# A change to a kernel

A Trainium2 kernel in raw Bass. Each change is traced through the code before it is run; then its result is given, and at the end why.

## The inputs

The reference program's inputs, by name, type and shape:

~~~text
x: float32 [4, 512, 512]
fside_BxSxS_0: float32 [4, 512, 512]
cond_512: float32 [4, 128]
L0_cond_w: float32 [512]
L0_cond_u: float32 [512]
L0_attn_Wq: float32 [512, 512]
L0_attn_Wk: float32 [512, 512]
L0_attn_Wv: float32 [512, 512]
L0_attn_Wg: float32 [512, 512]
L0_attn_Wo: float32 [512, 512]
L0_attn_gamma: float32 [512]
L0_attn_beta: float32 [512]
L0_cond2_w: float32 [512]
L0_cond2_u: float32 [512]
L0_ffn_gate_weight: float32 [16, 512]
L0_ffn_e_score_correction_bias: float32 [16]
L0_ffn_gate_proj: float32 [16, 352, 512]
L0_ffn_up_proj: float32 [16, 352, 512]
L0_ffn_down_proj: float32 [16, 512, 352]
L0_ffn_shared_gate_w: float32 [704, 512]
L0_ffn_shared_up_w: float32 [704, 512]
L0_ffn_shared_down_w: float32 [512, 704]
L1_cond_w: float32 [512]
L1_cond_u: float32 [512]
L1_attn_W_in: float32 [2192, 512]
L1_attn_W_theta: float32 [32, 512]
L1_attn_W_lambda: float32 [16, 512]
L1_attn_W_out: float32 [512, 1024]
L1_attn_B_bias: float32 [1, 64]
L1_attn_C_bias: float32 [1, 64]
L1_attn_A_log: float32 [16]
L1_attn_D_param: float32 [16]
L1_attn_dt_bias: float32 [16]
L1_cond2_w: float32 [512]
L1_cond2_u: float32 [512]
L1_ffn_gate_w: float32 [2048, 512]
L1_ffn_up_w: float32 [2048, 512]
L1_ffn_down_w: float32 [512, 2048]
~~~

## The kernel

This version passes the check below. Parts that the changes do not touch are left out, as marked.

~~~python
from contextlib import ExitStack
import concourse.bass as bass
from concourse import mybir
import numpy as np
F32 = mybir.dt.float32
F32R = mybir.dt.float32r
BF16 = mybir.dt.bfloat16
U32 = mybir.dt.uint32
ALU = mybir.AluOpType
ACT = mybir.ActivationFunctionType
AX = mybir.AxisListType
P = 128
NB, T, D = 4, 512, 512
NC = D // P
NT = T // P
# ... lines 16 to 21 stand in the diff
GUW, DW = 2 * NC * P, D
TOPK = 6
SLOTS = 256
NTL = (NB * T * TOPK + NE * (SLOTS - 1)) // SLOTS
CAP = NB * T
# ... lines 27 to 37 left out
    def __init__(self, sem, per, unit=1, before=0):
        self.sem, self.per, self.unit, self.before = sem, per, unit, before
    def at(self, b, k):
        return (b * self.per + k + self.before) * self.unit
def constant_table():
    parts = {}
    eye = np.eye(P)
    parts["ident"] = eye
    parts["ones"] = np.ones((P, P))
    parts["avg_d"] = np.full((P, P), 1.0 / D)
    parts["shift"] = np.eye(P, k=1)
# ... lines 49 to 58 stand in the diff
        rope[m, m + SN // 2] = 1.0
    parts["rope"] = rope
    parts["avg_n"] = np.full((P, SN), 1.0 / SN)
    parts["avg_h"] = np.full((P, SN), 1.0 / SH)
    parts["tri"] = np.triu(np.ones((P, P)))
    parts["low16"] = np.tile(np.tril(np.ones((NE, NE)), -1).reshape(1, -1), (P, 1))
    parts["low4"] = np.tile(np.tril(np.ones((4, 4)), -1).reshape(1, -1), (P, 1))
    expert = np.arange(NE)
    parts["ebase"] = np.tile(expert * CAP - 1.0, (P, 1))
    parts["eidx"] = np.tile(expert, (P, 1))
    parts["cidx"] = np.tile(np.arange(TOPK), (P, 1))
    parts["jidx"] = np.tile(np.arange(NTL), (P, 1))
    parts["tokid"] = np.arange(NB * NT) * P + np.arange(P)[:, None]
    parts["eps"] = np.tile(np.array([[1e-5, 1.1920929e-07, 1.0, 0.0]]), (P, 1))
    at, n = {}, 0
    for k, v in parts.items():
        at[k] = (n, v.shape[1])
        n += v.shape[1]
    return at, np.concatenate(list(parts.values()), 1).astype(np.float32)
def value_selectors():
    selv = np.zeros((P, GK, HPC, GK), np.float32)
    for h in range(HPC):
        for v in range(GK):
            selv[h * GK + v, v, h, :] = 1.0
    return selv.reshape(P, -1)
def expert_rows():
    sel = np.zeros((3, NE, NE * EI), np.float32)
    for e in range(NE):
        sel[:, e, e * EI:(e + 1) * EI] = 1.0
    return sel.reshape(3 * NE, -1)
# ... lines 89 to 94 stand in the diff
    d_gu = nc.dram_tensor("scratch_gu", [NE, P, 2 * NC, EI], F32, kind="Internal").ap()
    d_ids = nc.dram_tensor("scratch_ids", [NE * CAP, 1], U, kind="Internal").ap()
    d_y = nc.dram_tensor("scratch_y", [NTL * SLOTS, D], F32, kind="Internal").ap()
    ctx = ExitStack()
    with ctx:
        def sb(name, cols, parts=P):
            return ctx.enter_context(nc.sbuf_tensor("sb_" + name, [parts, cols], F32))
        def ev(name, per, unit=1, before=0):
            return Event(ctx.enter_context(nc.semaphore(name)), per, unit, before)
        def series(name, steps, once=False):
            sem = ctx.enter_context(nc.semaphore(name))
            return [Event(sem, 0 if once else steps, 1, i) for i in range(steps)]
        banks = [ctx.enter_context(nc.psum_tensor(f"bank{i}", [P, 512], F32)) for i in range(8)]
        def bank(i, rows=P):
            return banks[i][0:rows, :]
        passed = ctx.enter_context(nc.semaphore("passed"))
        def hold(eng):
            eng.sem_inc(passed, 1)
        const = sb("const", ctab.shape[1])
        def cst(name, rows=P):
            a, n = cat[name]
            return const[0:rows, a:a + n]
        eps_ln, eps_rms, one = (const[:, cat["eps"][0] + i:cat["eps"][0] + i + 1] for i in range(3))
        xT = sb("xT", NC * T)
        hT = sb("hT", NC * T)
# ... lines 120 to 122 left out
        def carve(n, parts=P):
            pos[0] += n
            return small[0:parts, pos[0] - n:pos[0]]
        wu = carve(LAYERS * 2 * NC)
# ... lines 127 to 133 left out
        gb = carve(2 * NC)
        gate_bias = carve(NE)
        comb = carve(NT * NE)
        gwT = carve(NC * NE)
# ... lines 138 to 153 left out
        NTK = NT * TOPK
# ... lines 155 to 159 left out
        tile_tab = comb.bitcast(U), gwT.bitcast(U)
        WCOLS = 17408
        work = sb("work", WCOLS)
        def w(a, n, parts=P):
            assert a + n <= WCOLS, (a, n)
            return work[0:parts, a:a + n]
# ... lines 166 to 176 stand in the diff
        setup_pe, wo_beta = series("setup_pe", 2, once=True)
        setup_act, wo_scaled = series("setup_act", 2, once=True)
# ... lines 179 to 198 left out
        prep_a = ev("prep_a", 0)
        prep_q = ev("prep_q", 0)
# ... lines 201 to 217 stand in the diff
        h1_ready, m_mask, m_slot = series("row_dve", 3)
        ln_cent = ev("ln_cent", NC)
# ... lines 220 to 298 left out
        def ch(ap, c):
            return ap[:, c * T:(c + 1) * T]
        def r3(ap, n):
            return ap.rearrange("p (a n) -> p a n", n=n)
# ... lines 303 to 324 stand in the diff
        zeros = inter[1][:, 0:NE * CAP // P]
        ekp, eup = (R[2][:, i * 1024:(i + 1) * 1024] for i in range(2))
        nf2, nb2 = (R[3][:, i * 1024:(i + 1) * 1024] for i in range(2))
        fmin_e, fmin_u = small2[:, 4 * T:5 * T], w(16896, T)
        fch = [big[:, 11264 + s * T:11264 + (s + 1) * T] for s in range(2)]
        egu = [w(a, 2 * NC * EC * P).rearrange("p (a o) -> p a o", o=EC * P) for a in (10240, 0, 3584)]
        edn = [w(a, EC * D) for a in (13312, 6656, 8192)]
        hg = [r3(big[:, a:a + 2 * D], D) for a in (768, 9408)]
        yo = [w(14848 + s * 1024, 1024) for s in range(2)]
        xt = [r3(xT[:, s * 1024:(s + 1) * 1024], SLOTS) for s in range(2)]
        einter = [hT[:, s * 768:(s + 1) * 768] for s in range(2)]
        esg = big[:, 0:768]
        NIN, NQV = 4, 3
# ... lines 338 to 406 left out
        block = ctx.enter_context(nc.Block())
# ... lines 408 to 419 stand in the diff
                    sp.wait_ge(r_done.sem, r_done.at(m - 2, 1))
                sp.dma_start(fch[m % 2], A["fT"][b][c]).then_inc(ld_f[m % 2].sem, 16)
            def lay_out(e):
                n = 0
                while n < EI:
                    t, at = divmod(ST * P + e * EI + n, P)
                    k = min(P - at, EI - n)
                    src = A["moe_w"][t][:, 0:GUW].rearrange("p (a o) -> p a o", o=P)[:, :, at:at + k]
                    sp.dma_start(d_gu[e][:, :, n:n + k], src).then_inc(relaid.sem, 16)
                    n += k
            pieces = sum((ST * P + (e + 1) * EI - 1) // P - (ST * P + e * EI) // P + 1 for e in range(NE))
# ... lines 431 to 441 stand in the diff
                b, _, c = pair_of(m)
                sp.wait_ge(r_done.sem, r_done.at(m, 1))
                for g in range(2):
                    sp.dma_start(d_r[b, g][:, c, :], ch(R[g], c)).then_inc(st_r[m % 2].sem, 16)
            def load_prep(i):
                if i >= NIN:
                    sp.wait_ge(prep_q.sem, i - NIN + 1)
                sp.dma_start(pin[i % NIN], A["w_fq"][i] if i < NFQ else A["w_mx"][i - NFQ])\
                  .then_inc(prep_ld[i % NIN].sem, 16)
            def store_prep(i):
                s = i % 2
                sp.wait_ge(prep_c.sem, i + 1)
                if i < NFQ:
                    dst = scratch_fq[i // 4][:, :, (i % 4) * P:(i % 4 + 1) * P]
                else:
                    k = i - NFQ
                    dst = scratch_mx[k // 12][(k // 4) % 3][:, :, (k % 4) * P:(k % 4 + 1) * P]
                sp.dma_start(dst, r3(pt_[s], P)).then_inc(prep_st[s].sem, 16)
# ... lines 460 to 488 left out
            for b in range(NB):
                if b + 1 < NB:
                    if b:
                        sp.wait_ge(st_x1.sem, st_x1.at(b - 1, 1))
                    sp.dma_start(r3(X1[(b + 1) % 2], T), A["xT"][b + 1]).then_inc(ld_x.sem, 16)
                m0 = NC * (b + 1)
# ... lines 495 to 503 stand in the diff
                    sp.dma_start(d_h[b * T + t * P:b * T + (t + 1) * P, :], hrow[t % 2])\
# ... lines 505 to 551 left out
            for b in range(NB):
# ... lines 553 to 564 left out
                for ib in range(FB):
# ... lines 566 to 568 left out
                    elif ib == 1:
# ... lines 570 to 577 left out
            sp.dma_start(out[NB - 1], r3(X2[(NB - 1) % 2][:, :], T)).then_inc(stored.sem, 16)
# ... lines 579 to 641 stand in the diff
                for k in range(NC):
                    pe.wait_ge(ln_cent.sem, ln_cent.at(b, k + 1))
                    for oc in range(NC):
                        mm = pe.matmul(bank(OB[oc]), wo[:, k, oc * P:(oc + 1) * P], ch(yT, k),
# ... lines 646 to 648 left out
                    if k == 0:
                        for q in range(NC):
                            pe.wait_ge(ln_sq.sem, ln_sq.at(b, q + 1))
                            mm = pe.matmul(bank(6), cst("avg_d"), ch(ysq, q), start=(q == 0), stop=(q == NC - 1))
                        mm.then_inc(ln_var.sem, 1)
            def route_and_share(b):
# ... lines 655 to 675 left out
                for j in range(ST):
                    for which, event, free in ((0, m_gate, m_silu), (1, m_up, m_prod)):
                        if j:
                            pe.wait_ge(free.sem, free.at(b, j))
                        for k in range(NC):
                            a = (which * NC + k) * P
                            mm = pe.matmul(bank(4 + which), shw[j][:, a:a + P], ch(h1, k),
                                           start=(k == 0), stop=(k == NC - 1))
                        mm.then_inc(event.sem, 1)
                    if j == 1:
                        pe.wait_ge(m_mask.sem, m_mask.at(b, 1))
                        pe.matmul(bank(7)[:, 64:128], cst("tri"), rk[:, 448:512], start=True, stop=True)
                        pe.matmul(bank(7)[:, 128:192], cst("ones"), rk[:, 448:512], start=True, stop=True)\
                          .then_inc(m_pref.sem, 1)
# ... lines 690 to 706 stand in the diff
                for c in range(NC):
# ... lines 708 to 711 left out
            def expert_x(j):
                pe.wait_ge(e_rows[j % 2].sem, 32 * (j // 2 + 1))
                for s in range(2):
                    if j:
                        pe.wait_ge(e_xt.sem, e_xt.at(j - 1, s + 1))
                    for c in range(NC):
                        mm = pe.transpose(bank(XB[s])[:, c * P:(c + 1) * P], hg[j % 2][:, s, c * P:(c + 1) * P], idn)
# ... lines 719 to 776 left out
            for b in range(NB):
# ... lines 778 to 788 left out
                for i in range(NT * 4):
                    k, m = i // 4, (2, 3, 0, 1)[i % 4]
                    if i == 2:
# ... lines 792 to 797 left out
                        pe.matmul(bank(5, SN), cst("avg_h", SH), dtt, start=True, stop=True).then_inc(s_dtavg.sem, 1)
# ... lines 799 to 973 left out
        def ratio_exps(act, m, second):
# ... lines 975 to 977 left out
            else:
                act.wait_ge(r_min.sem, r_min.at(m, 1))
                act.activation(ekp[:, T:2 * T], fmin_e, ACT.Exp)
                act.activation(eup[:, T:2 * T], fmin_u, ACT.Exp).then_inc(r_exp.sem, 1)
        @block.scalar
        def _(act):
# ... lines 984 to 990 stand in the diff
            act.activation(dec0, dec0, ACT.Exp, scale=-1.0).then_inc(setup_act.sem, 1)
# ... lines 992 to 998 stand in the diff
                for n in steps:
                    if n % 3 == 0:
# ... lines 1001 to 1033 stand in the diff
                act.wait_ge(ln_var.sem, ln_var.at(b, 1))
                act.activation(sdv, bank(6), ACT.Sqrt, bias=eps_ln).then_inc(ln_sd.sem, 1)
                for c in range(NC):
                    act.wait_ge(x1a.sem, x1a.at(b, c + 1))
                    act.activation(ch(h1, c), ch(X1[b % 2], c), ACT.Sigmoid).then_inc(sig1.sem, 1)
                act.wait_ge(m_logit.sem, m_logit.at(b, 1))
                act.activation(comb, bank(7)[:, 0:NT * NE], ACT.Sigmoid).then_inc(m_score.sem, 1)
                for t in range(NT):
# ... lines 1042 to 1044 left out
                    act.activation(hrow[t % 2], bank(4 + t % 2), ACT.Copy).then_inc(m_hrow.sem, 1)
# ... lines 1046 to 1074 left out
            def expert_y(j):
                for s in range(2):
# ... lines 1077 to 1081 left out
                    act.activation(yo[j % 2][:, s * D:(s + 1) * D], bank(s), ACT.Copy).then_inc(e_y.sem, 1)
            expert_xt(0)
            for j in range(NTL):
# ... lines 1085 to 1097 left out
                for i in prep_tiles(j - 1):
# ... lines 1099 to 1101 left out
                    act.activation(pt_[i % 2], bank(7), ACT.Copy).then_inc(prep_c.sem, 1)
# ... lines 1103 to 1105 left out
            def sigmoid2(b, k):
                act.wait_ge(x2_ready.sem, x2_ready.at(b, k + 1))
                act.activation(tile_of(hT, k), tile_of(X2[b % 2], k), ACT.Sigmoid).then_inc(sig2.sem, 1)
            for k in range(NT):
                sigmoid2(0, k)
            for b in range(NB):
                act.wait_ge(s_proj.sem, s_proj.at(b, 1))
                act.activation(vt, bank(2)[64:64 + SH, :], ACT.Copy).then_inc(s_raw.sem, 1)
# ... lines 1114 to 1117 left out
                act.activation(lamt, bank(2)[96:96 + SH, :], ACT.Sigmoid).then_inc(s_th.sem, 1)
# ... lines 1119 to 1148 left out
                def normalise(k):
                    act.wait_ge(s_yr.sem, s_yr.at(b, k + 1))
                    act.activation(Yt[k % 2], Yt[k % 2], ACT.Copy, scale=ss[:, 2:3]).then_inc(s_yn.sem, 1)
# ... lines 1152 to 1156 left out
                for k in range(NT):
# ... lines 1158 to 1168 left out
                    act.activation(ss[:, 1:2], ss[:, 0:1], ACT.Sqrt, bias=eps_rms, scale=1.0 / DI).then_inc(s_yss.sem, 1)
                normalise(NT - 1)
                y_evacuate(NT - 1)
                for k in range(NT):
                    act.wait_ge(x3_ready.sem, x3_ready.at(b, k + 1))
                    act.activation(tile_of(hT, k), tile_of(X2[b % 2], k), ACT.Sigmoid).then_inc(sig3.sem, 1)
                for i in range(FB * NT + 1):
                    if b + 1 < NB and i >= 8 and i % 2 == 0 and i < 16:
                        sigmoid2(b + 1, (i - 8) // 2)
                    if i < NT:
                        act.wait_ge(f_tq.sem, f_tq.at(b, i + 1))
                        act.activation(xqT[:, :, i * P:(i + 1) * P], r3(bank(6), P), ACT.Copy).then_inc(f_xT.sem, 1)
# ... lines 1181 to 1185 left out
                    if i:
# ... lines 1187 to 1189 left out
                            act.wait_ge(f_down.sem, f_down.at(b, ib - 1))
                        act.activation(hqT[ib % 2][:, :, t * P:(t + 1) * P], r3(bank(6), P), ACT.Copy)\
# ... lines 1192 to 1210 stand in the diff
                for i in range(NTK):
                    tk = b * NT + i // TOPK
# ... lines 1213 to 1216 left out
            for j in range(NTL):
# ... lines 1218 to 1220 left out
                elif j:
# ... lines 1222 to 1269 left out
        def _(dve):
            tt, ts, stt = dve.tensor_tensor, dve.tensor_scalar, dve.scalar_tensor_tensor
            def bcast(ap, n):
                return ap.unsqueeze(2).to_broadcast([ap.shape[0], ap.shape[1], n])
# ... lines 1274 to 1311 left out
            def ratio_step(r):
# ... lines 1313 to 1316 left out
                if step % 3 == 0:
                    done = r_exp if step == 0 else r_exp2
                    dve.wait_ge(done.sem, done.at(m, 1))
# ... lines 1320 to 1323 left out
                    for a in range(2):
                        src = ekp[:, a * T:(a + 1) * T]
# ... lines 1326 to 1352 left out
            def gate0(b):
                for c in range(NC):
                    dve.wait_ge(sig0.sem, sig0.at(b, c + 1))
                    q = tt(ch(hT, c), ch(hT, c), ch(R[0], c), ALU.mult)
                q.then_inc(h0_ready.sem, 1)
            ratio_start(0)
            for r in range(24):
                if r == 21:
# ... lines 1361 to 1382 stand in the diff
                dve.wait_ge(ln_sd.sem, ln_sd.at(b, 1))
# ... lines 1384 to 1386 left out
                for oc in range(NC):
                    dve.wait_ge(o_done.sem, o_done.at(b, oc + 1))
                    tt(ch(ysq, oc), bank(OB[oc]), sdv, ALU.mult)
                    dve.drain()
                    stt(out=ch(x, oc), in0=ch(ysq, oc), scalar=wob[:, oc:oc + 1], in1=ch(x, oc),
# ... lines 1392 to 1397 left out
            def route(b):
                sc = comb
                sfc, pr, grp, gcm, grk = rk[:, 64:128], rk[:, 128:224], rk[:, 224:240], rk[:, 240:304], rk[:, 304:320]
                gcm2, rnk, wsum, mask = rk[:, 320:384], rk[:, 384:448], rk[:, 512:520], rk[:, 448:512]
# ... lines 1402 to 1412 left out
                def ranks(val, n, c1, c2, low, rank):
                    v3 = r3(val, n)
                    others = v3.unsqueeze(2).to_broadcast([P, NT, n, n])
                    own = v3.unsqueeze(3).to_broadcast([P, NT, n, n])
# ... lines 1417 to 1433 left out
                ts(mask, rnk, TOPK - 0.5, None, ALU.is_lt).then_inc(m_mask.sem, 1)
# ... lines 1435 to 1457 left out
            def place(b):
# ... lines 1459 to 1469 left out
                dst = sel_slot[:, b * NTK:(b + 1) * NTK]
# ... lines 1471 to 1474 left out
                dve.tensor_copy(slot_u[b % 2], dst).then_inc(m_slot.sem, 1)
                dve.drain()
            def tile_tables():
# ... lines 1478 to 1505 left out
                NALL = NB * NTK
                dims = [P, NALL, NE]
                own, off, phys = rk[:, 1024:1024 + NALL * NE], rk[:, 512:512 + NALL], rk[:, 640:640 + NALL]
# ... lines 1509 to 1520 left out
            def pads(i):
                dve.memset(egu[i][:, :, EI:EC * P], 0.0)
                dve.memset(edn[i][:, 2 * D:3 * D], 0.0).then_inc(e_pad[i].sem, 1)
            for b in range(NB):
# ... lines 1525 to 1547 left out
                for oc in range(NC):
                    tt(ch(x, oc), ch(x, oc), bank(oc), ALU.add).then_inc(x1b.sem, 1)
# ... lines 1550 to 1557 left out
            def block_scales(i):
                dve.wait_ge(prep_ld[i % NIN].sem, 16 * (i // NIN + 1))
                src, amx = pin[i % NIN], pamx[i % NQV]
# ... lines 1561 to 1574 left out
            def round_blocks(i):
                v, m, amx = pv[i % NQV], pm[i % NQV], pamx[i % NQV]
                dve.wait_ge(prep_a.sem, i + 1)
                if i < NFQ:
# ... lines 1579 to 1582 left out
                    stt(out=r3(pq[i % 2], P), in0=r3(v, P), scalar=MAGIC, in1=bcast(amx[:, 4:8], P),
                        op0=ALU.subtract, op1=ALU.mult).then_inc(prep_q.sem, 1)
                else:
# ... lines 1586 to 1592 left out
                    tt(r3(pq[i % 2], QB), r3(v, QB), bcast(amx[:, 16:32], QB), ALU.mult).then_inc(prep_q.sem, 1)
# ... lines 1594 to 1610 left out
            def weigh(b, k):
# ... lines 1612 to 1623 left out
                dve.sem_inc(y_sum.sem, 1)
# ... lines 1625 to 1629 left out
            def gate2(b, k):
# ... lines 1631 to 1633 left out
                tt(tile_of(hT, k), tile_of(hT, k), tile_of(R[2], k), ALU.mult).then_inc(h2_ready.sem, 1)
# ... lines 1635 to 1641 left out
            for b in range(NB):
# ... lines 1643 to 1645 left out
                stt(out=nab, in0=vt, scalar=-1.0, in1=vt, op0=ALU.mult, op1=ALU.min).then_inc(s_v.sem, 1)
# ... lines 1647 to 1708 left out
                tt(r3(dend, SH), r3(csl, SH), tm[:, :, 2, :], ALU.subtract).then_inc(s_tmc.sem, 1)
# ... lines 1710 to 1717 left out
                for k in range(NT):
                    def differences(g):
# ... lines 1720 to 1722 left out
                        tt(r3(Md[:, g % 2, :], P), r3(bank(5 + g % 2), P),
                           bcast(tm[:, k, 2, g * 4:(g + 1) * 4], P), ALU.subtract).then_inc(s_diff.sem, 1)
# ... lines 1725 to 1775 left out
                for k in range(NT):
# ... lines 1777 to 1781 left out
                    tt(tile_of(hT, k), tile_of(hT, k), tile_of(R[3], k), ALU.mult).then_inc(h_tile.sem, 1)
# ... lines 1783 to 1811 left out
                for oc in range(NC):
                    x = ch(X2[b % 2], oc)
                    tt(x, x, bank(oc), ALU.add).then_inc(x4_ready.sem, 1)
# ... lines 1815 to 1860 left out
def kernel(**inputs):
# ... lines 1862 to 1865 left out
    A = {k: nc.dram_tensor(k, list(v.shape), F32, kind="ExternalInput").ap() for k, v in arrays.items()}
# ... lines 1867 to 1872 left out
~~~

## The check

Each version is built for the chip and then run in the instruction-level simulator with its race detector on. The run must end, and the outputs must be finite and agree with the reference within bounds. A version can fail by a data race, a semaphore race, a deadlock, NaN or inf, wrong values, a read of memory that it has not written, or a refusal by the build. The simulator fills memory that was never written with NaN and refuses most reads of bytes that still belong to an earlier tile.

## Change 1, to the kernel above

~~~diff
--- before.py
+++ after.py
@@ -16,6 +16,7 @@
 LAYERS = 4
 GH, GK = 16, 32
 HPC = P // GK
+NL, NLM = 7, 4
 NE, EI, NSH = 16, 352, 2
 ST = -(-NSH * EI // P)
 MT = ST + NE * EI // P
@@ -49,10 +50,12 @@
     edge = np.zeros((P, P))
     edge[P - 1, 0] = 1.0
     parts["edge"] = edge
-    red = np.zeros((P, 15, HPC))
-    for h in range(HPC):
-        red[h * GK:(h + 1) * GK, 7, h] = 1.0
-    parts["red"] = red.reshape(P, -1)
+    head = np.arange(P) // GK
+    parts["own_head"] = (head[:, None] == head).astype(np.float32)
+    for i in range(NLM):
+        row, at, size = np.arange(P), np.arange(P // 2), 1 << i
+        parts[f"pairs{i}"] = ((row[:, None] // (2 * size) == at // size) &
+                              (row[:, None] % (2 * size) < size)).astype(np.float32)
     rope = np.zeros((P, SN))
     for m in range(SN // 2):
         rope[m + SN // 2, m] = -1.0
@@ -89,6 +92,8 @@
 def build(nc, A, out, scratch_fq, scratch_mx):
     cat, ctab = constant_table()
     U = mybir.dt.uint32
+    d_wo = nc.dram_tensor("scratch_wo", [P, NC * D], F32, kind="Internal").ap()
+    d_gb = nc.dram_tensor("scratch_gb", [P, 2 * NC], F32, kind="Internal").ap()
     d_x = nc.dram_tensor("scratch_x", [NB, P, NC, T], F32, kind="Internal").ap()
     d_h = nc.dram_tensor("scratch_h", [NB * T, D], F32, kind="Internal").ap()
     d_r = nc.dram_tensor("scratch_r", [NB, 2, P, NC, T], F32, kind="Internal").ap()
@@ -166,11 +171,10 @@
         RCOLS = 12288
         parts = sb("parts", RCOLS)
         big = parts[:, :]
-        vparts = ctx.enter_context(nc.sbuf_tensor("sb_vparts", [P, 4 * T], F32R))
-        selv_r = ctx.enter_context(nc.sbuf_tensor("sb_selv_r", [P, GK * P], F32R))
+        gla = sb("gla", 5632)
         small2 = sb("small2", 2 * T + 3 * T)
         ld_const = ev("ld_const", 0, 16)
-        ld_selv = ev("ld_selv", 0, 16)
+        by_head = ev("by_head", 0, 16)
         ld_shared = ev("ld_shared", 0, 16)
         ld_x = ev("ld_x", 1, 16)
         st_x1 = ev("st_x1", 1, 16)
@@ -201,17 +205,24 @@
         prep_t = ev("prep_t", 0)
         prep_c = ev("prep_c", 0)
         prep_st = [ev(f"prep_st{i}", 0, 16) for i in range(2)]
-        ld_gw = ev("ld_gw", NC, 16)
-        g_proj = ev("g_proj", NC)
-        g_evac = ev("g_evac", NC)
-        g_vlo = ev("g_vlo", NC)
-        NS = NC * GK
-        g_bc = ev("g_bc", NS)
-        g_scan = ev("g_scan", NS)
-        g_prod = ev("g_prod", NS, 1, 1)
-        NG = GK // 4
-        g_red = ev("g_red", NC * NG)
-        y_evac = ev("y_evac", NC, 1, 1)
+        NU = NB * NC
+        ld_gw = ev("ld_gw", 4, 16)
+        g_proj = ev("g_proj", 4)
+        g_evac = ev("g_evac", 4)
+        g_pool = ev("g_pool", 2)
+        g_qe = ev("g_qe", 1)
+        g_s = ev("g_s", NL)
+        g_upd = ev("g_upd", NL)
+        g_mrg = ev("g_mrg", NLM)
+        g_rect = ev("g_rect", NL - NLM)
+        g_kt = ev("g_kt", 1)
+        g_ktm = ev("g_ktm", 1)
+        g_kv = ev("g_kv", 1)
+        g_sbd = ev("g_sbd", 1)
+        g_d = ev("g_d", 1)
+        g_dv = ev("g_dv", 1)
+        g_y = ev("g_y", 1)
+        y_evac = ev("y_evac", 1)
         ld_wo = ev("ld_wo", 0, 16)
         ln_mean, ln_var, m_logit, m_pref = series("row_pe", 4)
         ln_sd, m_score = series("row_act", 2)
@@ -303,22 +314,28 @@
         def tile_of(x, k):
             return x[:, 0:NC * T].rearrange("p (c t) -> p c t", c=NC)[:, :, k * P:(k + 1) * P]
         gw = w(0, 4 * NC * P).rearrange("p (m c o) -> p m c o", m=4, c=NC)
-        qg, kg, ag = [[w(a + i * T, T) for a in (2048, 10240)] for i in range(3)]
-        NSB, NPB = 3, 6
+        qS, kS, aS = [[w(a + i * T, T) for i in range(2)] for a in (2048, 3072, 4096)]
+        qa, tots = w(5120, T), w(5632, T)
+        tot, at = [], 0
+        for i in range(1, NL + 1):
+            tot.append(tots[:, at:at + (T >> i)])
+            at += T >> i
+        qe = [gla[:, i * 2048:(i + 1) * 2048] for i in range(2)]
+        qk, dv, qc = gla[:, 4096:4608], gla[:, 4608:5120], gla[:, 5120:5504]
+        Am = [w(6144, 2048), big[:, 0:2048]]
+        Vt = [w(10240 + i * T, T) for i in range(2)]
+        ktm, Sbd = w(11264, 3 * P), w(11648, 3 * P)
+        PIECES = (3, 1, 0, 2)
         OB = (1, 2, 3, 7)
-        Sb = [w(3584 + s * T, T) for s in range(NSB)]
-        Pb = [w(5120 + s * T, T) for s in range(NPB)]
         yT = w(8192, NC * T)
         h1 = yT
         ysq = w(10240, NC * T)
         sdv = w(12288, T)
         wo = w(12800, NC * D).rearrange("p (c o) -> p c o", c=NC)
-        PB0, PB = (6, 5, 4, 7), (0, 1, 2, 3)
-        vhi, vlo = [[vparts[:, (2 * s + i) * T:(2 * s + i + 1) * T] for s in range(2)] for i in range(2)]
+        PB0 = (6, 5, 4, 7)
         X1 = [xT[:, :], w(14848, NC * T)]
         rk = w(3584, 3 * 1024)
         hrow = [w(6656 + s * 512, 512) for s in range(2)]
-        selv_raw = w(3584, GK * P)
         shw = [big[:, 2048 + j * (GUW + DW):2048 + (j + 1) * (GUW + DW)] for j in range(ST)]
         sgt = [small2[:, s * T:(s + 1) * T] for s in range(2)]
         inter = [small2[:, (2 + s) * T:(3 + s) * T] for s in range(2)]
@@ -408,12 +425,19 @@
         @block.sync
         def _(sp):
             for dst, src in ((const[:, :], A["consts"]), (condT, A["condT"]),
-                             (wu, A["wu"]), (gb, A["gb"]), (gwT, A["gwT"]),
+                             (wu, A["wu"]), (gwT, A["gwT"]),
                              (gate_bias, A["gate_bias"].rearrange("(a n) -> a n", a=1).to_broadcast([P, NE])),
                              (bcb, A["bc_bias"]), (alog, A["A_log"].rearrange("(a n) -> a n", n=1)),
                              (dtb, A["dt_bias"].rearrange("(a n) -> a n", n=1)),
                              (Dbc, A["D_param"].rearrange("(a n) -> a n", a=1).to_broadcast([P, SH]))):
                 sp.dma_start(dst, src).then_inc(ld_const.sem, 16)
+            for h in range(HPC):
+                for dst, src in ((d_wo, A["wo"].rearrange("p c o -> p (c o)")), (d_gb, A["gb"])):
+                    sp.dma_start(dst[h * GK:(h + 1) * GK].rearrange("(g j) n -> g j n", j=4),
+                                 src.rearrange("(j g h) n -> h g j n", j=4, h=HPC)[h]).then_inc(by_head.sem, 16)
+            def load_piece(c, i):
+                m = PIECES[i]
+                sp.dma_start(gw[:, m, :, :], A["w_qkvg"][c][:, m, :, :]).then_inc(ld_gw.sem, 16)
             def load_f(m):
                 b, _, c = pair_of(m)
                 if m >= 2:
@@ -431,11 +455,13 @@
             load_f(0)
             load_f(1)
             sp.dma_start(r3(X1[0], T), A["xT"][0]).then_inc(ld_x.sem, 16)
-            sp.dma_start(gw, A["w_qkvg"][0]).then_inc(ld_gw.sem, 16)
-            sp.dma_start(selv_raw, A["selv"]).then_inc(ld_selv.sem, 16)
-            sp.dma_start(wo, A["wo"]).then_inc(ld_wo.sem, 16)
+            for i in range(4):
+                load_piece(0, i)
             for j in range(ST):
                 sp.dma_start(shw[j], A["moe_w"][j]).then_inc(ld_shared.sem, 16)
+            sp.wait_ge(by_head.sem, 16 * 2 * HPC)
+            sp.dma_start(wo, d_wo.rearrange("p (c o) -> p c o", c=NC)).then_inc(ld_wo.sem, 16)
+            sp.dma_start(gb, d_gb).then_inc(ld_wo.sem, 16)
             load_f(2)
             load_f(3)
             def store_r(m):
@@ -495,9 +521,11 @@
                 load_f(m0)
                 load_f(m0 + 1)
                 for c in range(1, NC + 1):
-                    sp.wait_ge(g_proj.sem, g_proj.at(b, c))
-                    if b * NC + c < NB * NC:
-                        sp.dma_start(gw, A["w_qkvg"][c % NC]).then_inc(ld_gw.sem, 16)
+                    u = b * NC + c
+                    for i in range(4):
+                        sp.wait_ge(g_proj.sem, g_proj.at(u - 1, i + 1))
+                        if u < NU:
+                            load_piece(c % NC, i)
                     lay_out(b * NC + c - 1)
                 for t in range(NT):
                     sp.wait_ge(m_hrow.sem, m_hrow.at(b, t + 1))
@@ -579,63 +607,120 @@
             sp.wait_ge(stored.sem, 16 * NB)
         @block.tensor
         def _(pe):
-            pe.wait_ge(ld_const.sem, 16 * 10)
+            pe.wait_ge(ld_const.sem, 16 * 9)
             idn = cst("ident")
             pe.matmul(bank(0)[:, 0:NB], cst("ones"), condT, start=True, stop=True).then_inc(setup_pe.sem, 1)
-            def project(banks_of, m, k):
-                return pe.matmul(bank(banks_of[m]), gw[:, m, k, :], ch(hT, k), start=(k == 0), stop=(k == NC - 1))
+            def project(u, i):
+                c, m = u % NC, PIECES[i]
+                if c and i == 0:
+                    pe.wait_ge(ld_gw.sem, ld_gw.at(u, 4))
+                if c and i >= 2:
+                    pe.wait_ge(g_evac.sem, g_evac.at(u, i - 1))
+                elif c > 1:
+                    pe.wait_ge(g_evac.sem, g_evac.at(u - 1, i + 3))
+                dst = bank(i % 2 if c else PB0[m])
+                for n in range(NT if m == 2 else 1):
+                    for k in range(NC):
+                        if m == 2:
+                            mm = pe.matmul(dst[:, n * P:(n + 1) * P], ch(hT, k)[:, n * P:(n + 1) * P], gw[:, m, k, :],
+                                           start=(k == 0), stop=(k == NC - 1))
+                        else:
+                            mm = pe.matmul(dst, gw[:, m, k, :], ch(hT, k), start=(k == 0), stop=(k == NC - 1))
+                mm.then_inc(g_proj.sem, 1)
+            def scores(u, i):
+                if i:
+                    pe.wait_ge(g_upd.sem, g_upd.at(u, i))
+                else:
+                    pe.wait_ge(g_qe.sem, g_qe.at(u, 1))
+                if i >= 2:
+                    done, k = (g_mrg, i - 1) if i - 2 < NLM else (g_rect, i - 1 - NLM)
+                    pe.wait_ge(done.sem, done.at(u, k))
+                elif u % NC == 0:
+                    pe.wait_ge(g_evac.sem, g_evac.at(u, 4))
+                else:
+                    pe.wait_ge(g_rect.sem, g_rect.at(u - 1, i + 2))
+                size, first = 1 << i, 2 + (u * NL + i) % 2 * 2
+                late = qe[u % 2].rearrange("p (h k n a l) -> p h k n a l", h=HPC, k=NT, a=2, l=size)
+                for k in range(NT):
+                    dst = bank(first + k // 2)[:, k % 2 * 256:k % 2 * 256 + 256]
+                    mm = pe.matmul(dst.rearrange("p (h n l) -> p h n l", h=HPC, l=size), kS[u % 2][:, k * P:(k + 1) * P],
+                                   late[:, :, k, :, 1, :], start=True, stop=True)
+                mm.then_inc(g_s.sem, 1)
+            def key_transposes(u):
+                pe.wait_ge(g_upd.sem, g_upd.at(u, NL))
+                pe.wait_ge(g_dv.sem, g_dv.at(u, 1))
+                for k in range(NT - 1):
+                    mm = pe.transpose(bank(7)[:, k * P:(k + 1) * P], kS[u % 2][:, k * P:(k + 1) * P], idn)
+                mm.then_inc(g_kt.sem, 1)
+            def states(u):
+                pe.wait_ge(g_ktm.sem, g_ktm.at(u, 1))
+                for k in range(NT - 1):
+                    mm = pe.matmul(bank(7)[:, k * P:(k + 1) * P], ktm[:, k * P:(k + 1) * P],
+                                   Vt[u % 2][:, k * P:(k + 1) * P], start=True, stop=True)
+                mm.then_inc(g_kv.sem, 1)
+            def same_step(u):
+                pe.wait_ge(g_pool.sem, g_pool.at(u, 2))
+                if u % NC:
+                    pe.wait_ge(g_sbd.sem, g_sbd.at(u - 1, 1))
+                for k in range(NT):
+                    mm = pe.matmul(bank(7)[:, 384 + k * HPC:384 + (k + 1) * HPC], qk[:, k * P:(k + 1) * P],
+                                   cst("own_head")[:, ::GK], start=True, stop=True)
+                mm.then_inc(g_d.sem, 1)
+            def values(u, blocks):
+                if 0 in blocks:
+                    pe.wait_ge(g_rect.sem, g_rect.at(u, NL - NLM))
+                    pe.wait_ge(g_mrg.sem, g_mrg.at(u, NLM))
+                    if u:
+                        pe.wait_ge(y_evac.sem, y_evac.at(u - 1, 1))
+                for k in blocks:
+                    for h in range(HPC):
+                        a = k * P + h * GK
+                        pe.matmul(bank(6)[h * GK:(h + 1) * GK, k * P:(k + 1) * P], Vt[u % 2][:, a:a + GK],
+                                  Am[u % 2][:, (k * HPC + h) * P:(k * HPC + h + 1) * P], start=(k == 0), stop=False)
+            def values_end(u):
+                for k in range(NT):
+                    pe.matmul(bank(6)[:, k * P:(k + 1) * P], dv[:, k * P:(k + 1) * P], idn, start=False, stop=False)
+                pe.wait_ge(g_sbd.sem, g_sbd.at(u, 1))
+                for k in range(NT - 1):
+                    mm = pe.matmul(bank(6)[:, (k + 1) * P:(k + 2) * P], Sbd[:, k * P:(k + 1) * P],
+                                   qc[:, k * P:(k + 1) * P], start=False, stop=(k == NT - 2))
+                mm.then_inc(g_y.sem, 1)
             def chunk(b, c):
                 u = b * NC + c
-                pe.wait_ge(g_evac.sem, u + 1)
-                pe.wait_ge(g_vlo.sem, u + 1)
-                hold(pe)
-                if c < NC - 1:
-                    pe.wait_ge(ld_gw.sem, (u + 2) * 16)
-                    hold(pe)
-                for v in range(GK):
-                    if v >= 3:
-                        pe.wait_ge(g_scan.sem, u * GK + v - 2)
-                    elif c:
-                        pe.wait_ge(g_scan.sem, u * GK)
-                    selv = selv_r[:, v * P:(v + 1) * P]
-                    pe.matmul(bank(5 + v % 3), selv, vhi[c % 2], start=True, stop=False)
-                    pe.matmul(bank(5 + v % 3), selv, vlo[c % 2], start=False, stop=True).then_inc(g_bc.sem, 1)
-                    if c < NC - 1 and v % 3 < 2 and v < 24:
-                        n = v // 3 * 2 + v % 3
-                        mm = project(PB, n // NC, n % NC)
-                        if n == 4 * NC - 1:
-                            mm.then_inc(g_proj.sem, 1)
-                    if v >= 6 and v % 4 == 2:
-                        reduce_group(b, c, v // 4 - 1)
-                    if c and v == 2:
-                        reduce_group(b, c - 1, NG - 1)
-                    if c == NC - 1 and v in (8, 10, 12):
-                        k = (v - 8) // 2
-                        pe.matmul(bank(0), cst("avg_d"), ch(yT, k), start=(k == 0), stop=False)
-                    if b == 0 and c == NC - 1 and v in (16, 18, 20, 22):
-                        if v == 16:
-                            pe.wait_ge(ld_wo.sem, 16)
-                        oc = (v - 16) // 2
+                for i in range(NL):
+                    scores(u, i)
+                    if i == 0 and c:
+                        key_transposes(u - 1)
+                    if i == 1 and c:
+                        states(u - 1)
+                    if i < 3 and c < NC - 1:
+                        project(u + 1, i)
+                    if i == 3:
+                        same_step(u)
+                    if i in (3, 4) and c:
+                        values(u - 1, range(2 * i - 6, 2 * i - 4))
+                    if i == 4 and c:
+                        values_end(u - 1)
+                    if i == 5 and c < NC - 1:
+                        project(u + 1, 3)
+                    if b == 0 and c == NC - 1 and i < NC:
+                        if i == 0:
+                            pe.wait_ge(ld_wo.sem, 32)
                         for k in range(NC):
-                            mm = pe.matmul(bank(1)[:, oc:oc + 1], wo[:, k, oc * P:(oc + 1) * P],
+                            mm = pe.matmul(bank(1)[:, i:i + 1], wo[:, k, i * P:(i + 1) * P],
                                            gb[:, NC + k:NC + k + 1], start=(k == 0), stop=(k == NC - 1))
-                        if v == 22:
+                        if i == NC - 1:
                             mm.then_inc(wo_beta.sem, 1)
                 if c == NC - 1:
-                    reduce_group(b, c, NG - 1)
-            def reduce_group(b, c, g):
-                u = b * NC + c
-                pe.wait_ge(g_prod.sem, u * GK + 4 * g + 5)
-                if g == 0:
-                    pe.wait_ge(y_evac.sem, u + 1)
-                    hold(pe)
-                red = cst("red")[:, (7 - g) * HPC:(15 - g) * HPC]
-                for j in range(4):
-                    mm = pe.matmul(bank(4)[32 * j:32 * j + 32, :], red, Pb[(c * GK + 4 * g + j) % NPB],
-                                   start=(g == 0), stop=(g == NG - 1))
-                mm.then_inc(g_red.sem, 1)
+                    pe.wait_ge(y_evac.sem, y_evac.at(u - 1, 1))
+                    for k in range(NC - 1):
+                        pe.matmul(bank(0), cst("avg_d"), ch(yT, k), start=(k == 0), stop=False)
+                    key_transposes(u)
+                    values(u, range(NT))
+                    states(u)
+                    values_end(u)
             def attention_out(b):
-                pe.wait_ge(y_evac.sem, y_evac.at(b, NC))
+                pe.wait_ge(y_evac.sem, y_evac.at(b * NC + NC - 1, 1))
                 pe.matmul(bank(0), cst("avg_d"), ch(yT, NC - 1), start=False, stop=True).then_inc(ln_mean.sem, 1)
                 if b == 0:
                     pe.wait_ge(wo_scaled.sem, wo_scaled.at(0, 1))
@@ -690,17 +775,14 @@
                     if j:
                         shared_down(j - 1)
                 shared_down(ST - 1)
-            pe.wait_ge(ld_gw.sem, 16)
             for b in range(NB):
                 pe.wait_ge(h0_ready.sem, b + 1)
+                pe.wait_ge(ld_gw.sem, ld_gw.at(b * NC, 4))
                 if b:
-                    pe.wait_ge(ld_gw.sem, ld_gw.at(b, 1))
                     pe.wait_ge(m_slot.sem, m_slot.at(b - 1, 1))
                     pe.wait_ge(m_prod.sem, m_prod.at(b - 1, ST))
-                for m in range(4):
-                    for k in range(NC):
-                        mm = project(PB0, m, k)
-                mm.then_inc(g_proj.sem, 1)
+                for i in range(4):
+                    project(b * NC, i)
                 if b:
                     pe.wait_ge(x1b.sem, x1b.at(b - 1, NC))
                     hold(pe)
@@ -984,7 +1066,7 @@
             act.sem_inc(y_evac.sem, 1)
             act.wait_ge(setup_pe.sem, setup_pe.at(0, 1))
             act.activation(tf, bank(0)[:, 0:NB], ACT.Sigmoid)
-            act.wait_ge(ld_const.sem, 16 * 10)
+            act.wait_ge(ld_const.sem, 16 * 9)
             act.activation(dec0.rearrange("p (l c) -> p l c", l=LAYERS), wu4[:, :, 0, :], ACT.Exp)
             act.activation(negA, alog, ACT.Exp)
             act.drain()
@@ -992,7 +1074,7 @@
             def sigmoids0(b):
                 act.wait_ge(ld_x.sem, 16 * (b + 1))
                 if b:
-                    act.wait_ge(g_proj.sem, g_proj.at(b - 1, NC))
+                    act.wait_ge(g_proj.sem, g_proj.at(b * NC - 1, 4))
                 for c in range(NC):
                     act.activation(ch(hT, c), ch(X1[b % 2], c), ACT.Sigmoid).then_inc(sig0.sem, 1)
             def exps(m, steps):
@@ -1001,33 +1083,77 @@
                         ratio_exps(act, m + n // 6, n % 6 == 3)
             exps(0, range(6))
             sigmoids0(0)
-            act.wait_ge(ld_selv.sem, 16)
-            for h in range(2):
-                act.activation(selv_r[:, h * 2048:(h + 1) * 2048], selv_raw[:, h * 2048:(h + 1) * 2048], ACT.Copy)
             exps(0, range(6, 24))
-            def evacuate(b, c):
-                s = c % 2
-                act.wait_ge(g_proj.sem, g_proj.at(b, c + 1))
-                if c >= 2:
-                    act.wait_ge(g_prod.sem, g_prod.at(b, (c - 1) * GK))
-                q, k, v, g = PB if c else PB0
-                act.activation(vhi[s], bank(v), ACT.Copy)
-                act.activation(ag[s], bank(g), ACT.Sigmoid)
-                act.activation(kg[s], bank(k), ACT.Copy)
-                act.activation(qg[s], bank(q), ACT.Copy, scale=float(GK) ** -0.5).then_inc(g_evac.sem, 1)
+            def evacuate(u, i):
+                c, m = u % NC, PIECES[i]
+                act.wait_ge(g_proj.sem, g_proj.at(u, i + 1))
+                if m == 0 and u >= 2:
+                    act.wait_ge(g_pool.sem, g_pool.at(u - 2, 2))
+                src = bank(i % 2 if c else PB0[m])
+                dst = (qS, kS, Vt, aS)[m][u % 2]
+                if m == 3:
+                    q = act.activation(dst, src, ACT.Sigmoid)
+                elif m == 0:
+                    q = act.activation(dst, src, ACT.Copy, scale=float(GK) ** -0.5)
+                else:
+                    q = act.activation(dst, src, ACT.Copy)
+                q.then_inc(g_evac.sem, 1)
+            def spread(u):
+                act.wait_ge(g_pool.sem, g_pool.at(u, 1))
+                for h in range(HPC):
+                    r = slice(h * GK, (h + 1) * GK)
+                    q = act.activation(qe[u % 2][r, h * T:(h + 1) * T], qa[r, :], ACT.Copy)
+                q.then_inc(g_qe.sem, 1)
+            def rectangles(u, i):
+                act.wait_ge(g_s.sem, g_s.at(u, i + 1))
+                if i == NLM:
+                    act.wait_ge(g_mrg.sem, g_mrg.at(u, NLM))
+                size, first = 1 << i, 2 + (u * NL + i) % 2 * 2
+                dst = Am[u % 2].rearrange("p (g n a l) -> p g n a l", g=16, a=2, l=size)
+                for half in range(2):
+                    src = bank(first + half).rearrange("p (g n l) -> p g n l", g=8, l=size)
+                    for n in range(P // 2 // size):
+                        r = slice(2 * size * n, 2 * size * n + size)
+                        q = act.activation(dst[r, 8 * half:8 * half + 8, n, 1, :], src[r, :, n, :], ACT.Copy)
+                q.then_inc(g_rect.sem, 1)
+            def carry_over(u):
+                act.wait_ge(g_upd.sem, g_upd.at(u, NL))
+                for h in range(HPC):
+                    r = slice(h * GK, (h + 1) * GK)
+                    act.activation(qc[r, :], qe[u % 2][r, h * T + P:(h + 1) * T], ACT.Copy)
+                act.wait_ge(g_kt.sem, g_kt.at(u, 1))
+                act.activation(ktm, bank(7)[:, 0:3 * P], ACT.Copy).then_inc(g_ktm.sem, 1)
+            def y_out(u):
+                act.wait_ge(g_y.sem, g_y.at(u, 1))
+                act.activation(ch(yT, u % NC), bank(6), ACT.Copy).then_inc(y_evac.sem, 1)
             for b in range(NB):
-                evacuate(b, 0)
+                for i in range(4):
+                    evacuate(b * NC, i)
+                spread(b * NC)
                 for c in range(NC):
+                    u = b * NC + c
+                    if c:
+                        carry_over(u - 1)
                     if c + 1 < NC:
-                        evacuate(b, c + 1)
+                        for i in range(3):
+                            evacuate(u + 1, i)
                     elif b == 0:
                         act.wait_ge(wo_beta.sem, wo_beta.at(0, 1))
                         act.activation(wob, bank(1)[:, 0:NC], ACT.Copy)
                         for k in range(NC):
                             q = act.activation(wo[:, k, :], wo[:, k, :], ACT.Copy, scale=gb[:, k:k + 1])
                         q.then_inc(wo_scaled.sem, 1)
-                    act.wait_ge(g_red.sem, g_red.at(b, (c + 1) * NG))
-                    act.activation(ch(yT, c), bank(4), ACT.Copy).then_inc(y_evac.sem, 1)
+                    rectangles(u, 4)
+                    if c:
+                        y_out(u - 1)
+                    if c + 1 < NC:
+                        spread(u + 1)
+                    rectangles(u, 5)
+                    if c + 1 < NC:
+                        evacuate(u + 1, 3)
+                    rectangles(u, 6)
+                carry_over(b * NC + NC - 1)
+                y_out(b * NC + NC - 1)
                 for c in range(NC):
                     act.wait_ge(ln_cent.sem, ln_cent.at(b, c + 1))
                     act.activation(ch(ysq, c), ch(yT, c), ACT.Square).then_inc(ln_sq.sem, 1)
@@ -1192,19 +1318,25 @@
                            .then_inc(f_hT.sem, 1)
         @block.gpsimd
         def _(pool):
-            pool.sem_inc(g_prod.sem, 1)
             pool.memset(zeros, 0.0)
+            for x in (qe[0], qe[1], Am[1]):
+                pool.memset(x, 0.0)
             pool.drain()
             pool.dma_start(d_ids.rearrange("(p n) o -> p (n o)", p=P), zeros.bitcast(U)).then_inc(ids_zero.sem, 16)
             for b in range(NB):
                 if b:
                     pool.wait_ge(st_h[0].sem, st_h[0].at(b - 1, 2))
                     pool.wait_ge(st_h[1].sem, st_h[1].at(b - 1, 2))
-                for i in range(NS):
-                    pool.wait_ge(g_scan.sem, g_scan.at(b, i + 1))
-                    if i >= NPB:
-                        pool.wait_ge(g_red.sem, g_red.at(b, (i - NPB) // 4 + 1))
-                    pool.tensor_tensor(Pb[i % NPB], Sb[i % NSB], qg[i // GK % 2], ALU.mult).then_inc(g_prod.sem, 1)
+                pool.memset(Am[0], 0.0)
+                pool.drain()
+                for u in range(b * NC, (b + 1) * NC):
+                    pool.wait_ge(g_evac.sem, g_evac.at(u, 3))
+                    if u:
+                        pool.wait_ge(g_qe.sem, g_qe.at(u - 1, 1))
+                    pool.tensor_tensor(qa, qS[u % 2], aS[u % 2], ALU.mult).then_inc(g_pool.sem, 1)
+                    if u:
+                        pool.wait_ge(g_d.sem, g_d.at(u - 1, 1))
+                    pool.tensor_tensor(qk, qS[u % 2], kS[u % 2], ALU.mult).then_inc(g_pool.sem, 1)
                 if b == 0:
                     pool.wait_ge(ids_zero.sem, 16)
                 pool.wait_ge(m_slot.sem, m_slot.at(b, 1))
@@ -1361,22 +1493,56 @@
                     gate0(0)
                 ratio_step(r)
             def attention(b):
-                def v_low(c):
-                    dve.wait_ge(g_evac.sem, g_evac.at(b, c + 1))
-                    tt(vlo[c % 2], bank((PB if c else PB0)[2]), vhi[c % 2].bitcast(F32), ALU.subtract)\
-                        .then_inc(g_vlo.sem, 1)
-                v_low(0)
-                for i in range(NS):
-                    c, s = i // GK, i % NSB
-                    if i % GK == GK - 2 and c + 1 < NC:
-                        v_low(c + 1)
-                    if i >= NSB:
-                        dve.wait_ge(g_prod.sem, g_prod.at(b, i - NSB + 1))
-                    dve.wait_ge(g_bc.sem, g_bc.at(b, i + 1))
-                    kv = bank(5 + i % GK % 3)
-                    tt(kv, kv, kg[c % 2], ALU.mult)
-                    dve.drain()
-                    dve.tensor_tensor_scan(Sb[s], ag[c % 2], kv, 0.0, ALU.mult, ALU.add).then_inc(g_scan.sem, 1)
+                def level(u, i):
+                    size = 1 << i
+                    now = tot[i - 1] if i else aS[u % 2]
+                    now2 = r3(now, 2)
+                    n = T // 2 // size
+                    dve.wait_ge(g_s.sem, g_s.at(u, i + 1))
+                    if i == 0:
+                        dve.wait_ge(g_pool.sem, g_pool.at(u, 2))
+                    late = qe[u % 2].rearrange("p (h n a l) -> p h n a l", h=HPC, a=2, l=size)[:, :, :, 1, :]
+                    tt(late, late, now2[:, :, 0].unsqueeze(1).unsqueeze(3).to_broadcast([P, HPC, n, size]), ALU.mult)
+                    early = kS[u % 2].rearrange("p (n a l) -> p n a l", a=2, l=size)[:, :, 0, :]
+                    tt(early, early, bcast(now2[:, :, 1], size), ALU.mult).then_inc(g_upd.sem, 1)
+                    tt(tot[i], now2[:, :, 0], now2[:, :, 1], ALU.mult)
+                    if i < NLM:
+                        if i == 0 and u >= 2:
+                            dve.wait_ge(g_y.sem, g_y.at(u - 2, 1))
+                        first = 2 + (u * NL + i) % 2 * 2
+                        dst = Am[u % 2].rearrange("p (g n a l) -> p g n a l", g=16, a=2, l=size)
+                        mask = cst(f"pairs{i}").bitcast(U32).rearrange("p (n l) -> p n l", l=size).unsqueeze(1)\
+                            .to_broadcast([P, 8, P // 2 // size, size])
+                        for half in range(2):
+                            q = dve.copy_predicated(dst[:, 8 * half:8 * half + 8, :, 1, :], mask,
+                                                    bank(first + half).rearrange("p (g n l) -> p g n l", g=8, l=size))
+                        q.then_inc(g_mrg.sem, 1)
+                    dve.drain()
+                def block_states(u):
+                    dve.wait_ge(g_kv.sem, g_kv.at(u, 1))
+                    own = cst("own_head").unsqueeze(1).to_broadcast([P, NT - 1, P])
+                    q = tt(r3(Sbd, P), r3(bank(7)[:, 0:3 * P], P), own, ALU.mult)
+                    for k in range(1, NT - 1):
+                        dve.drain()
+                        a, e = Sbd[:, (k - 1) * P:k * P], Sbd[:, k * P:(k + 1) * P]
+                        q = stt(out=e, in0=a, scalar=tot[NL - 1][:, k:k + 1], in1=e, op0=ALU.mult, op1=ALU.add)
+                    q.then_inc(g_sbd.sem, 1)
+                    dve.drain()
+                def same_step(u):
+                    dve.wait_ge(g_d.sem, g_d.at(u, 1))
+                    dve.wait_ge(g_evac.sem, g_evac.at(u, 4))
+                    if u:
+                        dve.wait_ge(g_y.sem, g_y.at(u - 1, 1))
+                    tt(r3(dv, GK), r3(Vt[u % 2], GK), bcast(bank(7)[:, 384:400], GK), ALU.mult).then_inc(g_dv.sem, 1)
+                for c in range(NC):
+                    u = b * NC + c
+                    for i in range(NL):
+                        level(u, i)
+                        if i == 2 and c:
+                            block_states(u - 1)
+                        if i == 5:
+                            same_step(u)
+                block_states(b * NC + NC - 1)
                 dve.wait_ge(ln_mean.sem, ln_mean.at(b, 1))
                 for c in range(NC):
                     tt(ch(yT, c), ch(yT, c), bank(0), ALU.subtract).then_inc(ln_cent.sem, 1)
~~~

### Trace

1. Hunks in the diff's order.
 - Constants: `NL, NLM = 7, 4`; table `red` is replaced by `own_head` and `pairs0..3`.
 - DRAM scratch `d_wo`, `d_gb` is added; SBUF `vparts`, `selv_r` become `gla`; `ld_selv` becomes `by_head`.
 - Semaphores: `ld_gw`, `g_proj`, `g_evac` count 4 per unit; new `g_pool` to `g_y`; `y_evac = ev("y_evac", 1)` replaces `ev("y_evac", NC, 1, 1)`.
 - Buffer carving: `qS/kS/aS`, `qa`, `tots`, `qe`, `qk`, `dv`, `qc`, `Am`, `Vt`, `ktm`, `Sbd`.
 - Sync queue: 9 constant loads, 8 regrouping DMAs, piecewise `gw` loads, late `wo`/`gb`.
 - TensorE: `project`, `scores`, `values` and others on banks 0 to 7.
 - ScalarE: constant count 9; split `evacuate`, `spread`, `rectangles`, `carry_over`, `y_out`.
 - GpSimd: initial `g_prod` increment removed, memsets and products added. VectorE: `level`, `block_states`, `same_step`.

2. Space. `vparts` plus `selv_r` held 2048+4096 = 6144 columns, and `gla` holds 5632. The table loses 60 columns and gains 128+4·64 = 384, so +324. The net is smaller.

3. Constant and regrouped loads. The loop lists const, condT, wu, gwT, gate_bias, bcb, alog, dtb, Dbc: nine, matching `16 * 9`. `by_head` receives 2·4 increments of 16 = 128 and the wait is `16 * 2 * HPC` = 128. Both `wo` and `gb` raise `ld_wo`, and TensorE waits 32 before the first read. Closed.

4. `gw` pieces. Piece i of unit u is issued after `g_proj.at(u - 1, i + 1)`, the last reader of that slice. `ld_gw.at(u,4)` = 16(4u+4) cannot be met by pieces of u+1, since those need projections of u that follow this wait. Closed.

5. Partition starts and operands. `rectangles` with size 16 starts at 0, 32, 64, 96; size 32 at 0, 64; size 64 at 0. `values` writes quadrant h with `start=(k == 0)`: the PSUM page of the Trainium skill says such a matmul clears the bits of the bank over the written quadrant, so the k=1..3 columns overwrite on first touch and the later `start=False` passes add. Sound.

6. Bank 7. `same_step(u)` waits `g_sbd` of u-1; `key_transposes` waits `g_dv`; `states` waits `g_ktm`. For c = 0 the gate projection there is covered by `g_evac.at(u, 4)` in `scores`. Closed.

7. Banks 0 and 1 under projection. For u=3, piece 3 goes to bank 1 at i=5 of chunk 2, and ScalarE reads it in `evacuate(3,3)`, placed after `rectangles(2,5)` and before `rectangles(2,6)`. Question: what orders that read before the beta matmul `bank(1)[:, i:i + 1]` with i=0 in chunk 3? `scores(3,0)` waits `g_qe.at(3,1)` (`spread(3)`, earlier on ScalarE) and `g_rect.at(2,2)` = 8, which is `rectangles(2,5)`, also earlier. `key_transposes(2)` waits `g_upd(2,7)` and `g_dv(2,1)`; the VectorE work behind those waits only `g_s`, `g_d`, `g_evac(2,4)` and `g_y(1)`. Only `scores(3,1)`, waiting `g_rect.at(2,3)`, implies the evacuation, and that comes after the beta matmul for i=0. So a TensorE write and a ScalarE read of bank 1 are unordered. The PSUM page names such same-bank access a collision.

8. `y_evac`. The first context line of the ScalarE hunk keeps `act.sem_inc(y_evac.sem, 1)`. The old event had `before=1` to count it; the new one has `before=0`, so `at(u,1)` = u+1, while after the y_out of unit u the semaphore holds u+2. Every wait on it is one evacuation early. By contrast the matching `g_prod` increment on GpSimd was removed with its event.

9. Consequences by hand. In chunk 3 of b=0, `pe.wait_ge(y_evac.sem, y_evac.at(u - 1, 1))` asks 3, met by 1 plus y_out(0), y_out(1). The next lines read `ch(yT, 2)`, which `y_out(2)` writes. Is that write ordered otherwise? `y_out(2)` follows `rectangles(3,4)` on ScalarE; TensorE's last wait there, in `scores(3,6)`, is `g_rect.at(3,1)`, which is `rectangles(3,4)` itself. Not ordered.

10. `attention_out(0)` asks `at(3,1)` = 4, met by 1 plus y_outs 0, 1, 2. TensorE queues the `avg_d` matmul on `ch(yT, 3)` right behind `values_end(3)`, while `y_out(3)` still waits for `g_y(3)`. This read precedes the write in practice, with nothing ordering the two.

11. `values(u)` with the early count: it also waits `g_rect.at(u,3)`, that is `rectangles(u,6)`, which stands after `y_out(u-1)` on ScalarE. Bank 6 reuse is therefore covered.

12. `Am` reuse: the copies of u into `Am[u%2]` wait `g_y(u-2)` in `level`, and `rectangles(u,4)` waits `g_mrg(u,4)`. `qe` is zeroed on GpSimd before the first `g_pool`, and `spread` waits `g_pool`. Both close.

13. Weighing. The build meets nothing it must refuse in the printed lines, and no wait lacks its increment; the surplus `y_evac` only releases early. The first unordered pair is bank 1 in chunk 3, followed by `yT` chunk 2 and then the certain early read of `yT` chunk 3. The last could also surface as a read of unwritten bytes, but the races come earlier in the program. The forecast is a data race.

Verdict before the run: it fails with a data race (chance of passing: 3 in 100).

### Result

The version failed with a data race.

~~~text
PsumBankConflict: PSUM bank conflict (core 0): PE WRITE(bank1) and the earlier Activation READ(bank1) both use PSUM bank 1, partitions 0-31, and nothing orders them: the earlier instruction is Activation instruction #104 and engine PE is only synchronized with Activation instructions through #103.
Prior Instruction I-13885 : ACT Activation wait:S[g_proj]>=16 out=[dt.float32@sb_work_set+10752:[[17408, 128], [1, 512]]] in=[dt.float32@bank1_set:[[512, 128], [1, 512]], 0, 1, 0] func=ActivationFunctionType.Copy  update:S[g_evac]++1
Current Instruction I-4436 :  PE Matmult wait:S[ld_wo]>=32 out=[dt.float32@bank1_set:[[512, 128], [1, 1]]] in=[dt.float32@sb_small_set+132:[[1024, 128], [1, 1]], dt.float32@sb_work_set+12800:[[17408, 128], [1, 128]]] start_tensor_calc=True stop_tensor_calc=False tile_size=(128, 128) tile_position=(0, 0) 
~~~

## Trying a fix

Step 7 names it: Activation #104 is `evacuate(3, 3)` reading bank 1, counted by `g_evac` 16, and the PE matmul behind `ld_wo` 32 is the i = 0 beta product, with PE synchronized only through #103. Steps 8 to 10 found the surplus `y_evac` increment; both are mended.

~~~diff
--- before.py
+++ after.py
@@ -706,4 +706,5 @@
                     if b == 0 and c == NC - 1 and i < NC:
                         if i == 0:
+                            pe.wait_ge(g_evac.sem, g_evac.at(u, 4))
                             pe.wait_ge(ld_wo.sem, 32)
                         for k in range(NC):
@@ -1064,5 +1065,4 @@
         @block.scalar
         def _(act):
-            act.sem_inc(y_evac.sem, 1)
             act.wait_ge(setup_pe.sem, setup_pe.at(0, 1))
             act.activation(tf, bank(0)[:, 0:NB], ACT.Sigmoid)
~~~

`g_evac.at(3, 4)` is 16, exactly the count the bank 1 read raises. Its projection is queued in chunk 2 and nothing before that evacuation needs chunk 3's beta, so no cycle arises. Without the surplus, `y_evac.at(u, 1)` means `y_out(u)`; each such wait follows the products that evacuation needs. Space is unchanged. The remaining risk is a hidden fault, likely in the left-out users of `big` or `work`. Chance of passing: 77 in 100.

The patched version passed the check.

The run confirms that the two patched hunks together leave nothing the check refuses; the patched version was not run on a chip. The `g_evac` wait cures the bank fault. No run tested the removal of the `y_evac` increment alone, so it is not proven by itself. Given up is the overlap of the i = 0 beta product with `evacuate(3, 3)`. The wait could also stand at the head of chunk 3.

## Why change 1 failed

The rule comes from the message and the PSUM page of the Trainium skill: the accesses of two engines to one bank and quadrant must be ordered by semaphores, directly or through other waits, whichever columns they touch. The old `chunk` began with `pe.wait_ge(g_evac.sem, u + 1)`, which the change removed. That page says a collision raises an error and colliding reads mostly return wrong data, so on a chip the run could end in either if the two overlap.

The trace in hindsight. The forecast was right, and step 7 decided it.

One detail in step 7 is false: the VectorE work "waits only `g_s`, `g_d`, `g_evac(2,4)` and `g_y(1)`". It also waits `g_pool.at(2, 2)`, `g_y.at(0, 1)` and, in `block_states(1)`, `g_kv.at(1, 1)`. None covers `evacuate(3, 3)`, so the finding stands.

Steps 8 to 10 named a second fault, the kept increment of `y_evac`. The failing run stopped before it could show. The patched version drops that line, so it lacks the fault, but no run showed it on its own.

To carry over. When a rewrite splits one evacuation wait into several finer ones, list every remaining access to each PSUM bank and quadrant, side computations included, and find the event that orders it after the last accesses there by other engines. When an event's initial offset is dropped, check that its initial increment goes too.
